# A change to a kernel

A Trainium2 kernel in raw Bass. Each change is traced through the code before it is run; then its result is given, and at the end why.

## The inputs

From the reference program:

~~~python
kernel_name = 'mk_hybrid_d1_jaxref_r4_a3fcd7'
~~~

The reference program's inputs, by name, type and shape:

~~~text
L0_attn_a_hidden_states: float32 [8, 512, 256]
L0_attn_a_Wq: float32 [256, 256]
L0_attn_a_bq: float32 [256]
L0_attn_a_Wk: float32 [256, 256]
L0_attn_a_bk: float32 [256]
L0_attn_a_Wv: float32 [256, 256]
L0_attn_a_bv: float32 [256]
L0_attn_a_Wo: float32 [256, 256]
L0_attn_a_bo: float32 [256]
L0_attn_b_conv_w: float32 [256, 1, 4]
L0_attn_b_conv_b: float32 [256]
L0_attn_b_x_proj_dt_w: float32 [64, 256]
L0_attn_b_dt_proj_w: float32 [256, 64]
L0_attn_b_dt_proj_b: float32 [256]
L0_attn_b_B_proj_w: float32 [16, 256]
L0_attn_b_C_proj_w: float32 [16, 256]
L0_attn_b_A_log: float32 [256, 16]
L0_attn_b_D_param: float32 [256]
L0_ffn_router_w: float32 [256, 8]
L0_ffn_w1: float32 [8, 256, 512]
L0_ffn_w3: float32 [8, 256, 512]
L0_ffn_w2: float32 [8, 512, 256]
~~~

## The kernel

This version passes the check below. Parts that the changes do not touch are left out, as marked.

~~~python
from contextlib import ExitStack
import concourse.bass as bass
from concourse import mybir
F32 = mybir.dt.float32
BF16 = mybir.dt.bfloat16
I32 = mybir.dt.int32
ALU = mybir.AluOpType
ACT = mybir.ActivationFunctionType
AX = mybir.AxisListType
P = 128
B, S, H = 8, 512, 256
NH, HD = 16, 16
T = B * S
NT = T // P
QT = S // P
HC = H // P
E, F = 8, 512
FC = F // P
# ... lines 19 to 23 left out
ROUTED = 2 * T
CAP = T + P
MTILES = ROUTED // P + E - 1
MTILES += MTILES % 2
# ... lines 28 to 34 stand in the diff
BIG = 3.0e38
LN_EXP = 'natural_log_exp_and_others'
MAGIC = 12582912.0
CF_ID, CF_TRI, CF_ONE = 0, P, 2 * P
CF_IOTA = 3 * P
CF_FRESH = CF_IOTA + QT * E
CF_REGION = CF_FRESH + QT * E
CF_PART = CF_REGION + E
CF_TB = CF_PART + 1
CF_N = CF_TB + MTILES * E
CB_ID, CB_MT, CB_MR, CB_SEL = 0, 128, 256, 384
# ... lines 46 to 52 stand in the diff
    mask_r = cb[:, CB_MR:CB_MR + P]
# ... lines 54 to 56 left out
    with ExitStack() as ctx:
        def sb(name, shape, dt=F32):
            return ctx.enter_context(nc.sbuf_tensor(name, shape, dt))
        def ps(name, shape):
            return ctx.enter_context(nc.psum_tensor(name, shape, F32))
        used = []
        def sem(name):
            used.append(sems.enter_context(nc.semaphore(name)))
            return used[-1]
# ... lines 66 to 70 left out
        mv = sb("at_mv", [P, QT, 2])
        lnvar = sb("at_lnvar", [P, QT])
        rstd = sb("at_rstd", [P, QT])
        pause = sb("at_pause", [P, 1])
        xh = sb("at_xh", [P, QT, H])
# ... lines 76 to 94 left out
        w_in = sem("w_in")
# ... lines 96 to 132 left out
        wo_sum = sem("wo_sum")
# ... lines 134 to 162 left out
        block = ctx.enter_context(nc.Block())
        @block.sync
        def _(sp):
# ... lines 166 to 204 left out
            def project(b, par):
                store_parts(b, par)
# ... lines 207 to 219 stand in the diff
                pass
# ... lines 221 to 243 left out
        def _(act):
# ... lines 245 to 283 left out
            def attend(b, par, nxt, more):
                for h in range(NH):
# ... lines 286 to 301 left out
                    if not isinstance(b, int) or b >= 1:
                        if h == 0:
# ... lines 304 to 309 stand in the diff
                        second_part(b + 1)
# ... lines 311 to 314 left out
            nc.scalar.preload_act_table_set(LN_EXP)
            act.wait_ge(w_in, 16 * NW)
# ... lines 317 to 322 stand in the diff
                if isinstance(b, int) and b == 1:
                    dve.wait_ge(x_rest, 16 * len(rest))
# ... lines 325 to 385 left out
            def attend(b, par, nxt, more):
                for h in range(NH):
# ... lines 388 to 396 left out
                    if not isinstance(b, int) or b >= 1:
# ... lines 398 to 403 left out
                        if h == 3:
# ... lines 405 to 410 stand in the diff
                    xb = x[:, bass.ds(QT * b + 2 * n, 2), :]
                    pair = misc[1 - n][:, :].rearrange("p (i e) -> p i e", i=2)
                    nc.vector.tensor_tensor(xb, xb, pair, ALU.add).then_inc(wo_evac, 1)
# ... lines 414 to 427 left out
            dve.wait_ge(wo_sum, 2 * B)
            way.stats(dve, B - 1)
# ... lines 430 to 435 stand in the diff
                pe.wait_ge(xh_ready, b + 1)
# ... lines 437 to 511 left out
            def weigh(b, par, h0):
                pe.wait_ge(exp_done, 3 * (NH * b + h0 + 2))
                if h0 % 4 == 0 and (h0 or not isinstance(b, int) or b >= 1):
                    pe.wait_ge(oT_evac, NH // 4 * b + h0 // 4)
                for kt in range(QT):
                    for h in (h0, h0 + 1):
                        r = slice(HG * (h % 4), HG * (h % 4) + HG)
                        last = nc.tensor.matmul(O[r, kt * P:S], V[par][:, kt, h, :],
                                                probs[h % 4][:, KOFF[kt]:KOFF[kt] + S - kt * P],
                                                start=kt == 0, stop=kt == QT - 1, skip_group_check=True)
                last.then_inc(pv_done, 2)
# ... lines 523 to 601 left out
def normalize_on_act(nc, act, to, x, b, mv, rstd, minus, shift, step, count):
    nc.scalar.activation(minus[:, :], rstd[:, :], ACT.Identity, scale=-1.0).then_inc(step, 1)
    act.wait_ge(step, 2 * count + 1)
    for i in range(QT):
        last = nc.scalar.activation(shift[:, i:i + 1], mv[:, i, 0:1], ACT.Identity, scale=minus[:, i:i + 1])
# ... lines 607 to 632 stand in the diff
        self.ones = cf[:, CF_ONE:CF_ONE + P]
        self.iota = cf[:, CF_IOTA:CF_IOTA + QT * E].rearrange("p (t e) -> p t e", e=E)
        self.fresh = cf[:, CF_FRESH:CF_FRESH + QT * E]
        self.region = cf[:, CF_REGION:CF_REGION + E]
        self.part = cf[:, CF_PART:CF_PART + 1]
        self.tiles = cf[:, CF_TB:CF_TB + MTILES * E].rearrange("p (t e) -> p t e", e=E)
    def begin(self, sems, ctx, turn_banks, logit_bank, xT=None):
        nc = self.nc
        def sb(name, shape, dt=F32):
            return ctx.enter_context(nc.sbuf_tensor(f"{self.tag}_{name}", shape, dt))
        def sem(name):
            self.used.append(sems.enter_context(nc.semaphore(f"{self.tag}_{name}")))
            return self.used[-1]
        self.used = []
        self.turn_banks, self.logit_bank = turn_banks, logit_bank
        self.stats_ = sb("stats", [P, QT, 6])
        self.mv = sb("mv", [P, QT, 2])
        self.lnvar = sb("lnvar", [P, QT])
        self.rstd = sb("rstd", [P, QT])
# ... lines 652 to 658 stand in the diff
        self.hot = [sb(f"hot{c}", [P, QT, E]) for c in range(2)]
        self.tmp = sb("tmp", [P, QT, E])
        self.pick = sb("pick", [P, QT])
        self.both = sb("both", [P, QT, E])
        self.total = sb("total", [P, E, QT])
        self.run = sb("run", [P, E, QT])
        self.place_ = sb("place", [P, QT, E])
        self.slotf = sb("slotf", [P, 2, QT])
        self.slot_now = [sb(f"slot_now{i}", [P, 2, QT], I32) for i in range(2)]
        self.tick = sb("tick", [P, 2])
# ... lines 669 to 677 left out
        self.step = sem("step")
        self.both_ready = sem("both_ready")
# ... lines 680 to 691 stand in the diff
        self.padf = sb("padf", [P, E])
# ... lines 693 to 704 stand in the diff
            last = nc.vector.bn_stats(self.stats_[:, i, :], self.x[:, QT * r + i, :])
# ... lines 706 to 711 left out
    def normalize(self, dve, r, par):
        nc = self.nc
# ... lines 714 to 725 stand in the diff
        def then(ins):
            nonlocal k
            self._then(dve, ins, r, k)
            k += 1
        def over_e(a):
            return a.rearrange("p (t a) -> p t a", a=1).to_broadcast([P, QT, E])
        dve.wait_ge(self.routed, r + 1)
        then(nc.vector.tensor_copy(self.lg[:, :, :], self.logit_bank[:, 0:QT * E].rearrange("p (t e) -> p t e", e=E)))
        for c in range(2):
# ... lines 735 to 739 left out
            if c == 0:
                then(nc.vector.scalar_tensor_tensor(out=self.lg[:, :, :], in0=self.hot[0][:, :, :], scalar=-BIG,
# ... lines 742 to 749 stand in the diff
        def then(ins):
            nonlocal k
            self._then(dve, ins, r, k)
            k += 1
# ... lines 754 to 762 left out
        ins = nc.vector.tensor_tensor(self.place_[:, :, :], self.logit_bank[:, 128:128 + QT * E].rearrange("p (t e) -> p t e", e=E),
                                      self.run[:, :, :].rearrange("p e t -> p t e"), ALU.add)
        ins.then_inc(self.placed, 1)
        dve.wait_ge(self.placed, r + 1)
        for c in range(2):
            then(nc.vector.tensor_tensor(self.tmp[:, :, :], self.hot[c][:, :, :], self.place_[:, :, :], ALU.mult))
# ... lines 769 to 776 stand in the diff
        def then(ins):
            nonlocal done
            done += 1
            ins.then_inc(self.step_end, 1)
            dve.wait_ge(self.step_end, done)
# ... lines 782 to 787 left out
        then(nc.vector.tensor_tensor_scan(self.ends[:, :], self.ones[:, 0:E], self.padded[:, :], 0.0, ALU.mult, ALU.add))
        then(nc.vector.tensor_tensor(self.tcmp[:, :, :], self.tiles,
# ... lines 790 to 814 stand in the diff
        nc.scalar.activation(self.lnvar[:, :], self.mv[:, :, 1], ACT.Ln, bias=self.eps[:, 0:1]).then_inc(self.ln_done, 1)
        act.wait_ge(self.ln_done, r + 1)
        nc.scalar.activation(self.rstd[:, :], self.lnvar[:, :], ACT.Exp, scale=-0.5).then_inc(self.rstd_ready, 1)
# ... lines 818 to 822 left out
    def turned_out(self, act, r):
# ... lines 824 to 832 stand in the diff
            for i in range(QT):
# ... lines 834 to 850 left out
    def start_pool(self, pool):
        for i in range(2):
            self._tick(1).then_inc(self.xh_free, 1)
# ... lines 854 to 859 stand in the diff
                pool.indirect_dma_start(out=self.xs, out_offset=bass.IndirectOffsetOnAxis(ap=self.slot_now[par][:, c, i:i + 1], axis=0),
                                        in_=self.xh[par][:, i, :], in_offset=None).then_inc(self.scattered, 16)
# ... lines 862 to 864 left out
    def finish_sp(self, sp):
        sp.wait_ge(self.pads_ready, 1)
        for e in range(E):
# ... lines 868 to 874 stand in the diff
        def sb(name, shape, dt=F32):
            return ctx.enter_context(nc.sbuf_tensor(f"{tag}_{name}", shape, dt))
        def ps(name, shape):
# ... lines 878 to 884 stand in the diff
        hT = [sb(f"hT{i}", [P, FC, P]) for i in range(2)]
        yo = sb("yo", [P, LB, H])
# ... lines 887 to 890 left out
# ... lines 891 to 896 stand in the diff
# ... lines 897 to 899 left out
# ... lines 900 to 906 stand in the diff
        block = ctx.enter_context(nc.Block())
        @block.sync
        def _(sp):
            for e in range(1, E):
                sp.wait_ge(w_in, 48 * e)
                for w, w_dram in zip(weights, weights_in):
# ... lines 913 to 932 stand in the diff
            def copy_x(t, par):
                act.wait_ge(x_turned, t + 1)
                nc.scalar.copy(xT[par][:, :, :], xT_p[:, 0:HC * P].rearrange("p (c t) -> p c t", c=HC)).then_inc(xT_ready, 1)
            def tile(t, par, more=True):
                act.wait_ge(gate_done, t + 1)
                nc.scalar.activation(gate[par][:, :], gate_p[par][:, :], ACT.Silu).then_inc(silu_done, 1)
                if more:
                    copy_x(t + 1, 1 - par)
                act.wait_ge(h_turned, t + 1)
                nc.scalar.copy(hT[par][:, :, :], hT_p[:, :, :]).then_inc(hT_ready, 1)
            copy_x(0, 0)
            with act.Fori(0, MTILES // 2 - 1) as it:
                for par in range(2):
                    tile(2 * it + par, par)
            tile(MTILES - 2, 0)
# ... lines 948 to 956 stand in the diff
                nc.vector.tensor_tensor(hid[par][:, :], gate[par][:, :], up_p[par][:, :], ALU.mult).then_inc(hid_ready, 1)
# ... lines 958 to 963 stand in the diff
                    gated(LB * it + n, n % 2)
# ... lines 965 to 977 stand in the diff
            def turn_x(t, par, n, round_):
                pe.wait_ge(loaded[n], 16 * (round_ + 1))
# ... lines 980 to 1027 left out
            for t in range(MTILES - LB, MTILES):
                turn_h(t, t % 2)
                if t + 1 < MTILES:
                    gate_up(t + 1, (t + 1) % 2)
# ... lines 1032 to 1084 stand in the diff
    with ExitStack() as ctx:
        def sb(name, shape, dt=F32):
            return ctx.enter_context(nc.sbuf_tensor(f"ma_{name}", shape, dt))
        def ps(name, shape):
            return ctx.enter_context(nc.psum_tensor(f"ma_{name}", shape, F32))
        def sem(name):
            return sems.enter_context(nc.semaphore(f"ma_{name}"))
# ... lines 1092 to 1102 left out
        mv = sb("mv", [P, QT, 2])
        lnvar = sb("lnvar", [P, QT])
        rstd = sb("rstd", [P, QT])
# ... lines 1106 to 1108 left out
        xh = sb("xh", [P, QT, H])
# ... lines 1110 to 1129 left out
        w_in = sem("w_in")
# ... lines 1131 to 1164 left out
        y_ready = sem("y_ready")
# ... lines 1166 to 1172 stand in the diff
                for n in sorted(norm):
# ... lines 1174 to 1190 left out
        block = ctx.enter_context(nc.Block())
# ... lines 1192 to 1197 stand in the diff
            sp.dma_start(wdt2[:, :], d["dt_proj_w"]).then_inc(w_in, 16)
            sp.dma_start(dtb[:, :], d["dt_proj_b"]).then_inc(w_in, 16)
            sp.dma_start(wbc[:, :, :], d["BC_proj_w"].rearrange(by_half, p=P)).then_inc(w_in, 16)
# ... lines 1201 to 1206 stand in the diff
                pool.wait_ge(log_z, b + 1)
# ... lines 1208 to 1227 left out
            def states(b, par, nxt, more):
                for n in range(2):
                    between(n, b, par, nxt, more, {}, prepare)
# ... lines 1231 to 1241 stand in the diff
        def _(act):
            nc.scalar.preload_act_table_set(LN_EXP)
            act.wait_ge(w_in, 16 * NW)
            nc.scalar.activation(A[:, :, :], A[:, :, :], ACT.Exp).then_inc(a_exp, 1)
# ... lines 1246 to 1295 left out
            def states(b, par, nxt, more):
                act.wait_ge(dt_ready, b + 1)
                for n in range(NS):
# ... lines 1299 to 1305 left out
                    if not isinstance(b, int) or b >= 1:
                        if n == 5:
                            way2.inv_std(act, b - 1)
# ... lines 1309 to 1319 stand in the diff
            for i in range(AHEAD):
                nc.vector.memset(dA[i][:, :, 0:1], 0.0)
            dve.wait_ge(w_in, 16 * NW)
            for c in range(HC):
                for k in range(TAPS):
                    nc.vector.tensor_scalar(taps[:, c, k, :], ident, convw[:, c, k:k + 1], None, ALU.mult)
# ... lines 1326 to 1338 stand in the diff
                dve.wait_ge(stat_done, b + 1)
# ... lines 1340 to 1369 left out
            def states(b, par, nxt, more):
                for n in range(NS):
                    if n < NS - 1:
                        drive(b, par, n + 1)
                    read(b, par, n)
# ... lines 1375 to 1386 stand in the diff
                            way2.stats(dve, b - 1)
                        if n == 14:
# ... lines 1389 to 1394 stand in the diff
                if not isinstance(b, int) or b >= 1:
# ... lines 1396 to 1402 left out
                for c in range(HC):
                    dve.wait_ge(y_turned, HC * b + c + 1)
                    xb = x[:, bass.ds(QT * b, QT), c * P:(c + 1) * P]
                    nc.vector.tensor_tensor(xb, xb, pp[c][:, :].rearrange("p (i e) -> p i e", i=QT), ALU.add).then_inc(y_added, 1)
            way2.start_dve(dve)
            schedule(dve, norm, {}, start, states)
            dve.wait_ge(y_added, HC * B)
# ... lines 1410 to 1415 stand in the diff
                pe.wait_ge(xh_ready, b + 1)
                if not isinstance(b, int) or b >= 2:
                    pe.wait_ge(y_added, HC * (b - 1))
# ... lines 1419 to 1507 left out
            pe.wait_ge(y_added, HC * B)
# ... lines 1509 to 1515 stand in the diff
        w1 = sb("w1", [P, E, HC, F])
        w3 = sb("w3", [P, E, HC, F])
        w2 = sb("w2", [P, E, FC, H])
        w_in = sems.enter_context(nc.semaphore(f"{tag}_w_in"))
        way.end(ctx)
        with nc.Block() as block:
# ... lines 1522 to 1570 stand in the diff
            way1 = router(keep1, "f1", pool_dmas[0])
            way2 = router(keep2, "f2", pool_dmas[1])
            with nc.Block() as block:
                @block.sync
                def _(sp):
                    for way in (way1, way2):
                        sp.dma_start(way.router[:, :, :], ffn_in[0].rearrange("(c p) e -> p c e", p=P)).then_inc(way.router_in, 16)
# ... lines 1578 to 1593 stand in the diff
    cf[:, CF_ID:CF_ID + P] = np.eye(P)
    cf[:, CF_TRI:CF_TRI + P] = i[:, None] < i[None, :]
    cf[:, CF_ONE:CF_ONE + P] = 1
    cf[:, CF_IOTA:CF_IOTA + QT * E] = np.tile(np.arange(E) - E, QT)
# ... lines 1598 to 1601 left out
    cb = np.zeros((P, CB_N), bf16)
# ... lines 1603 to 1621 left out
    cf, cb = _tables(_np, _ml.bfloat16)
# ... lines 1623 to 1638 left out
    cf_in, cb_in = dram("cf", cf), dram("cb", cb)
    attention_in = {k: dram(k, v) for k, v in attention.items()}
    mamba_in = {k: dram(k, v) for k, v in mamba.items()}
    ffn_in = [dram(k, v) for k, v in ffn.items()]
# ... lines 1643 to 1646 left out
~~~

## The check

Each version is built for the chip and then run in the instruction-level simulator with its race detector on. The run must end, and the outputs must be finite and agree with the reference within bounds. A version can fail by a data race, a semaphore race, a deadlock, NaN or inf, wrong values, a read of memory that it has not written, or a refusal by the build. The simulator fills memory that was never written with NaN and refuses most reads of bytes that still belong to an earlier tile.

## Change 1, to the kernel above

~~~diff
--- before.py
+++ after.py
@@ -28,7 +28,8 @@
 SPARE = MTILES - ROUTED // P
 ROWS = E * CAP + SPARE * P
 LB = 4
-RB = 8
+ROW_ID, ROW_W = H, H + 1
+HX = H + 1 + E
 NS, RANK, TAPS = 16, 64, 4
 BCR = 2 * NS
 MASKED = -1e30
@@ -46,7 +47,7 @@
 CB_N = CB_SEL + BCR * P
 def rows(v, n):
     return v.rearrange("(a n) -> a n", a=1).to_broadcast([P, n])
-def build_attention(nc, sems, x, cf, cb, d, eps, way, rest, x_rest):
+def build_attention(nc, sems, x, cf, cb, d, eps, way, rest, x_rest, x_kept, kept):
     ident = cf[:, CF_ID:CF_ID + P]
     ident_b = cb[:, CB_ID:CB_ID + P]
     mask_t = cb[:, CB_MT:CB_MT + P]
@@ -207,13 +208,22 @@
                 stack(b, par)
             def values(b, par):
                 pass
+            def keep(b):
+                done = 2 * (b + 1)
+                sp.compute_val(done)
+                sp.wait_ge(wo_sum, done)
+                sp.dma_start(x_kept[:, bass.ds(QT * b, QT), :], x[:, bass.ds(QT * b, QT), :]).then_inc(kept, 16)
             def attend(b, par, nxt, more):
+                if not isinstance(b, int) or b >= 1:
+                    keep(b - 1)
                 if nxt:
                     maxima(b + 1, 1 - par)
                 if more:
                     store_parts(b + 2, par)
                     stack(b + 2, par)
             schedule(sp, norm, project, values, maxima, attend)
+            keep(B - 1)
+            sp.wait_ge(kept, 16 * B)
         @block.gpsimd
         def _(pool):
             def norm(b):
@@ -304,6 +314,8 @@
                             way.inv_std(act, b - 1)
                         if h == 2:
                             way.turned_out(act, b - 1)
+                        if h == 4:
+                            way.ratios(act, b - 1)
                     if nxt and h == MAXIMA_SLOT:
                         first_part(b + 1)
                     if nxt and h == MAXIMA_SLOT + 1:
@@ -317,6 +329,7 @@
             schedule(act, norm, project, values, maxima, attend)
             way.inv_std(act, B - 1)
             way.turned_out(act, B - 1)
+            way.ratios(act, B - 1)
         @block.vector
         def _(dve):
             def norm_stats(b):
@@ -405,6 +418,7 @@
                             way.choose(dve, b - 1)
                         if h == 4:
                             way.place(dve, b - 1, 1 - par)
+                            way.weigh(dve, b - 1, 1 - par)
                 group(b, NH // 4 - 1)
                 for n in range(2):
                     dve.wait_ge(wo_psum, 2 * b + n + 1)
@@ -430,6 +444,7 @@
             way.normalize(dve, B - 1, (B - 1) % 2)
             way.choose(dve, B - 1)
             way.place(dve, B - 1, (B - 1) % 2)
+            way.weigh(dve, B - 1, (B - 1) % 2)
         @block.tensor
         def _(pe):
             def turn_tokens(b):
@@ -607,26 +622,23 @@
     last.then_inc(step, 1)
     act.wait_ge(step, 2 * count + 2)
     for i in range(QT):
-        last = nc.scalar.activation(to[:, i, :], x[:, QT * b + i, :], ACT.Identity, scale=rstd[:, i:i + 1],
+        last = nc.scalar.activation(to[:, i, 0:H], x[:, QT * b + i, :], ACT.Identity, scale=rstd[:, i:i + 1],
                                     bias=shift[:, i:i + 1])
     return last
 class Router:
-    CHOOSE, PLACE = 12, 9
+    CHOOSE, PLACE, WEIGH = 12, 9, 5
     def __init__(self, nc, keep_sems, keep, tag, x, cf, eps, zero, xs, scattered):
         def sb(name, shape, dt=F32):
             return keep.enter_context(nc.sbuf_tensor(f"{tag}_{name}", shape, dt))
         self.tag, self.zero, self.scattered = tag, zero, scattered
         self.router = sb("router", [P, HC, E])
-        self.slots = [sb(f"slots{c}", [P, NT], I32) for c in range(2)]
-        self.weights = [sb(f"weights{c}", [P, NT]) for c in range(2)]
         self.tile_expert = sb("tile_expert", [P, MTILES], I32)
         self.tile_row = sb("tile_row", [P, MTILES], I32)
         self.free = sb("free", [P, E])
-        self.slotr = sb("slotr", [P, 2, NT])
-        self.gap = sb("gap", [P, NT])
-        self.router_in, self.step_end, self.pads_ready, self.pads_in, self.gap_ready, self.ratio_ready = (
+        self.tile_expert_f = sb("tile_expert_f", [P, MTILES])
+        self.router_in, self.step_end, self.pads_ready, self.pads_in = (
             keep_sems.enter_context(nc.semaphore(f"{tag}_{name}"))
-            for name in ("router_in", "step_end", "pads_ready", "pads_in", "gap_ready", "ratio_ready"))
+            for name in ("router_in", "step_end", "pads_ready", "pads_in"))
         self.nc, self.x, self.eps, self.xs = nc, x, eps, xs
         self.ident = cf[:, CF_ID:CF_ID + P]
         self.earlier = cf[:, CF_TRI:CF_TRI + P]
@@ -652,7 +664,10 @@
         self.pause = sb("pause", [P, 1])
         self.minus = sb("minus", [P, QT])
         self.shift = sb("shift", [P, QT])
-        self.xh = [sb(f"xh{i}", [P, QT, H]) for i in range(2)]
+        self.xh = [sb(f"xh{i}", [P, QT, HX]) for i in range(2)]
+        self.gap = sb("gap", [P, QT])
+        self.ratio = sb("ratio", [P, QT])
+        self.share = [sb(f"share{c}", [P, QT]) for c in range(2)]
         self.xT = sb("xT", [P, HC, S]) if xT is None else xT
         self.lg = sb("lg", [P, QT, E])
         self.top = [sb(f"top{c}", [P, QT]) for c in range(2)]
@@ -680,12 +695,14 @@
         self.counted = sem("counted")
         self.placed = sem("placed")
         self.slot_ready = sem("slot_ready")
+        self.gap_ready = sem("gap_ready")
+        self.ratio_ready = sem("ratio_ready")
+        self.row_ready = sem("row_ready")
         self.xh_free = sem("xh_free")
     def end(self, ctx):
         nc = self.nc
         def sb(name, shape, dt=F32):
             return ctx.enter_context(nc.sbuf_tensor(f"{self.tag}_{name}", shape, dt))
-        self.gap1 = sb("gap1", [P, NT])
         self.padded = sb("padded", [P, E])
         self.ends = sb("ends", [P, E])
         self.delta = sb("delta", [P, E])
@@ -693,12 +710,16 @@
         self.pads = sb("pads", [P, E], I32)
         self.tcmp = sb("tcmp", [P, MTILES, E])
         self.tsum = sb("tsum", [P, MTILES])
-        self.cmp = sb("cmp", [P, 2, NT, E - 1])
-        self.less = sb("less", [P, 2, NT])
+        self.is_expert = sb("is_expert", [P, MTILES, E])
     def start_dve(self, dve):
         nc = self.nc
         nc.vector.tensor_copy(self.free[:, :], self.region).then_inc(self.step_end, 1)
         dve.wait_ge(self.step_end, 1)
+        for i in range(2):
+            for t in range(QT):
+                nc.vector.tensor_scalar(self.xh[i][:, t, ROW_ID:ROW_ID + 1], self.part, float((QT * (i - 2) + t) * P), None,
+                                        ALU.add).then_inc(self.row_ready, 1)
+        dve.wait_ge(self.row_ready, 2 * QT)
     def stats(self, dve, r):
         nc = self.nc
         for i in range(QT):
@@ -714,12 +735,12 @@
         dve.wait_ge(self.rstd_ready, r + 1)
         dve.wait_ge(self.xh_free, r + 1)
         for i in range(QT):
-            last = nc.vector.tensor_scalar(self.xh[par][:, i, :], self.x[:, QT * r + i, :], self.mv[:, i, 0:1],
+            last = nc.vector.tensor_scalar(self.xh[par][:, i, 0:H], self.x[:, QT * r + i, :], self.mv[:, i, 0:1],
                                            self.rstd[:, i:i + 1], ALU.subtract, ALU.mult)
         last.then_inc(self.xh_ready, 1)
     def _then(self, dve, ins, r, k):
         ins.then_inc(self.step, 1)
-        dve.wait_ge(self.step, (self.CHOOSE + self.PLACE) * r + k + 1)
+        dve.wait_ge(self.step, (self.CHOOSE + self.PLACE + self.WEIGH) * r + k + 1)
     def choose(self, dve, r):
         nc = self.nc
         k = 0
@@ -742,8 +763,7 @@
                                                     in1=self.lg[:, :, :], op0=ALU.mult, op1=ALU.add))
         assert k == self.CHOOSE
         nc.vector.tensor_tensor(self.both[:, :, :], self.hot[0][:, :, :], self.hot[1][:, :, :], ALU.add).then_inc(self.both_ready, 1)
-        nc.vector.tensor_tensor(self.gap[:, bass.ds(QT * r, QT)], self.top[1][:, :], self.top[0][:, :],
-                                ALU.subtract).then_inc(self.gap_ready, 1)
+        nc.vector.tensor_tensor(self.gap[:, :], self.top[1][:, :], self.top[0][:, :], ALU.subtract).then_inc(self.gap_ready, 1)
     def place(self, dve, r, par):
         nc = self.nc
         k = self.CHOOSE
@@ -769,8 +789,26 @@
             then(nc.vector.tensor_reduce(self.slotf[:, c, :], self.tmp[:, :, :], AX.X, ALU.add))
         assert k == self.CHOOSE + self.PLACE
         nc.vector.tensor_copy(self.slot_now[par][:, :, :], self.slotf[:, :, :]).then_inc(self.slot_ready, 1)
-        for c in range(2):
-            nc.vector.tensor_scalar(self.slotr[:, c, bass.ds(QT * r, QT)], self.slotf[:, c, :], 0.0, None, ALU.add)
+    def weigh(self, dve, r, par):
+        nc = self.nc
+        k = self.CHOOSE + self.PLACE
+        def then(ins):
+            nonlocal k
+            self._then(dve, ins, r, k)
+            k += 1
+        def over_e(a):
+            return a.rearrange("p (t a) -> p t a", a=1).to_broadcast([P, QT, E])
+        row_id = self.xh[par][:, :, ROW_ID:ROW_ID + 1]
+        row_w = self.xh[par][:, :, ROW_W:ROW_W + E]
+        dve.wait_ge(self.ratio_ready, r + 1)
+        then(nc.vector.tensor_scalar(self.gap[:, :], self.ratio[:, :], 1.0, None, ALU.add))
+        then(nc.vector.reciprocal(self.share[0][:, :], self.gap[:, :]))
+        then(nc.vector.tensor_tensor(self.share[1][:, :], self.ratio[:, :], self.share[0][:, :], ALU.mult))
+        then(nc.vector.tensor_tensor(row_w, self.hot[0][:, :, :], over_e(self.share[0][:, :]), ALU.mult))
+        then(nc.vector.tensor_tensor(self.tmp[:, :, :], self.hot[1][:, :, :], over_e(self.share[1][:, :]), ALU.mult))
+        assert k == self.CHOOSE + self.PLACE + self.WEIGH
+        nc.vector.tensor_scalar(row_id, row_id, float(2 * QT * P), None, ALU.add).then_inc(self.row_ready, 1)
+        nc.vector.tensor_tensor(row_w, row_w, self.tmp[:, :, :], ALU.add).then_inc(self.row_ready, 1)
     def finish_dve(self, dve):
         nc = self.nc
         done = 1
@@ -790,25 +828,17 @@
                                      self.ends[:, :].rearrange("p (a e) -> p a e", a=1).to_broadcast([P, MTILES, E]), ALU.is_ge))
         then(nc.vector.tensor_reduce(self.tsum[:, :], self.tcmp[:, :, :], AX.X, ALU.add))
         then(nc.vector.tensor_scalar(self.tile_expert[:, :], self.tsum[:, :], float(E - 1), None, ALU.min))
+        then(nc.vector.tensor_scalar(self.tile_expert_f[:, :], self.tsum[:, :], float(E - 1), -float(E), ALU.min, ALU.add))
+        then(nc.vector.tensor_tensor(self.is_expert[:, :, :], self.iota[:, 0:1, :].to_broadcast([P, MTILES, E]),
+                                     self.tile_expert_f[:, :].rearrange("p (t a) -> p t a", a=1).to_broadcast([P, MTILES, E]),
+                                     ALU.is_equal))
         then(nc.vector.tensor_scalar(self.delta[:, :], self.padded[:, :], -1.0, float(CAP), ALU.mult, ALU.add))
-        shape = [P, 2, NT, E - 1]
-        then(nc.vector.tensor_tensor(self.cmp[:, :, :, :], self.slotr[:, :, :].rearrange("p c (t a) -> p c t a", a=1).to_broadcast(shape),
-                                     self.region[:, 1:E].rearrange("p (a b e) -> p a b e", a=1, b=1).to_broadcast(shape), ALU.is_ge))
-        then(nc.vector.tensor_tensor(self.cmp[:, :, :, :], self.cmp[:, :, :, :],
-                                     self.delta[:, 0:E - 1].rearrange("p (a b e) -> p a b e", a=1, b=1).to_broadcast(shape), ALU.mult))
-        then(nc.vector.tensor_reduce(self.less[:, :, :], self.cmp[:, :, :, :], AX.X, ALU.add))
-        for c in range(2):
-            then(nc.vector.tensor_tensor(self.slots[c][:, :], self.slotr[:, c, :], self.less[:, c, :], ALU.subtract))
         then(nc.vector.scalar_tensor_tensor(out=self.delta[:, E - 1:E], in0=self.ends[:, E - 1:E], scalar=-float(ROUTED),
                                             in1=self.delta[:, E - 1:E], op0=ALU.add, op1=ALU.add))
         then(nc.vector.tensor_tensor(self.tcmp[:, :, :], self.tcmp[:, :, :],
                                      self.delta[:, :].rearrange("p (a e) -> p a e", a=1).to_broadcast([P, MTILES, E]), ALU.mult))
         then(nc.vector.tensor_reduce(self.tsum[:, :], self.tcmp[:, :, :], AX.X, ALU.add))
         then(nc.vector.tensor_tensor(self.tile_row[:, :], self.tsum[:, :], self.tiles[:, :, 0], ALU.add))
-        dve.wait_ge(self.ratio_ready, 1)
-        then(nc.vector.tensor_scalar(self.gap1[:, :], self.gap[:, :], 1.0, None, ALU.add))
-        then(nc.vector.reciprocal(self.weights[0][:, :], self.gap1[:, :]))
-        then(nc.vector.tensor_tensor(self.weights[1][:, :], self.gap[:, :], self.weights[0][:, :], ALU.mult))
     def inv_std(self, act, r):
         nc = self.nc
         act.wait_ge(self.var_ready, r + 1)
@@ -824,9 +854,9 @@
         for c in range(HC):
             act.wait_ge(self.turned, HC * r + c + 1)
             self.nc.scalar.copy(self.xT[:, c, :], self.turn_banks[c][:, :]).then_inc(self.xT_ready, 1)
-    def finish_act(self, act):
-        act.wait_ge(self.gap_ready, B)
-        self.nc.scalar.activation(self.gap[:, :], self.gap[:, :], ACT.Exp).then_inc(self.ratio_ready, 1)
+    def ratios(self, act, r):
+        act.wait_ge(self.gap_ready, r + 1)
+        self.nc.scalar.activation(self.ratio[:, :], self.gap[:, :], ACT.Exp).then_inc(self.ratio_ready, 1)
     def turn(self, pe, r, par):
         pe.wait_ge(self.xh_ready, r + 1)
         for c in range(HC):
@@ -854,6 +884,7 @@
             pool.wait_ge(self.xh_free, i + 1)
     def scatter(self, pool, r, par):
         pool.wait_ge(self.slot_ready, r + 1)
+        pool.wait_ge(self.row_ready, 2 * QT + 2 * (r + 1))
         self._tick(0)
         for c in range(2):
             for i in range(QT):
@@ -868,7 +899,7 @@
             row = sp.value_load(self.pads[0:1, e:e + 1], min_val=0, max_val=E * CAP - P)
             sp.dma_start(self.xs[bass.ds(row, P), :], self.zero[:, 0, :]).then_inc(self.pads_in, 16)
         sp.wait_ge(self.pads_in, 16 * E)
-def build_experts(nc, sems, tag, cf, weights, weights_in, w_in, xs, ys, tile_expert, tile_row, stored):
+def build_experts(nc, sems, tag, cf, weights, weights_in, w_in, xs, total, tile_expert, tile_row, is_expert, stored):
     ident = cf[:, CF_ID:CF_ID + P]
     w1, w3, w2 = weights
     with ExitStack() as ctx:
@@ -878,7 +909,10 @@
             return ctx.enter_context(nc.psum_tensor(f"{tag}_{name}", shape, F32))
         def sem(name):
             return sems.enter_context(nc.semaphore(f"{tag}_{name}"))
-        xin = sb("xin", [P, LB, H])
+        xin = sb("xin", [P, LB, HX])
+        row_w = sb("row_w", [P, LB, E])
+        row_share = sb("row_share", [P, LB])
+        row_id = sb("row_id", [P, LB], I32)
         xT = [sb(f"exT{i}", [P, HC, P]) for i in range(2)]
         gate = [sb(f"gate{i}", [P, F]) for i in range(2)]
         hid = [sb(f"hid{i}", [P, F]) for i in range(2)]
@@ -891,6 +925,8 @@
         out_p = [ps(f"out_p{i}", [P, 512]) for i in range(2)]
         loaded = [sem(f"loaded{i}") for i in range(LB)]
         x_turned = sem("ex_x_turned")
+        row_read = sem("ex_row_read")
+        row_known = sem("ex_row_known")
         xT_ready = sem("ex_xT_ready")
         gate_done = sem("ex_gate_done")
         up_done = sem("ex_up_done")
@@ -900,7 +936,6 @@
         hT_ready = sem("ex_hT_ready")
         out_done = sem("ex_out_done")
         y_ready = sem("ex_y_ready")
-        ys_t = ys.rearrange("(t p) h -> t p h", p=P)
         def rows_of(eng, m, t):
             row = eng.value_load(tile_row[0:1, bass.ds(t, 1)], min_val=0, max_val=ROWS - P)
             return m[bass.ds(row, P), :]
@@ -913,20 +948,31 @@
                     sp.dma_start(w[:, e], w_dram[e].rearrange("(c p) f -> p c f", p=P)).then_inc(w_in, 16)
         @block.gpsimd
         def _(pool):
+            def add_rows(t, n):
+                pool.wait_ge(y_ready, t + 1)
+                pool.indirect_dma_start(out=total, out_offset=bass.IndirectOffsetOnAxis(ap=row_id[:, n:n + 1], axis=0),
+                                        in_=yo[:, n, :], in_offset=None, bounds_check=T - 1, oob_is_err=False,
+                                        compute_op=ALU.add).then_inc(stored[n], 16)
+            def settled(round_, n):
+                pool.wait_ge(stored[n], 16 * (round_ + 1))
             for n in range(LB):
                 pool.dma_start(xin[:, n, :], rows_of(pool, xs, n)).then_inc(loaded[n], 16)
-            with pool.Fori(0, MTILES // LB - 1) as it:
+            def turn_over(t, n, round_, before):
+                pool.wait_ge(x_turned, t + 1)
+                pool.wait_ge(row_read, t + 1)
+                pool.dma_start(xin[:, n, :], rows_of(pool, xs, t + LB)).then_inc(loaded[n], 16)
+                if before is not None:
+                    settled(before, (n - 1) % LB)
+                add_rows(t, n)
+            for n in range(LB):
+                turn_over(n, n, 0, 0 if n else None)
+            with pool.Fori(1, MTILES // LB - 1) as it:
                 for n in range(LB):
-                    pool.wait_ge(x_turned, LB * it + n + 1)
-                    pool.dma_start(xin[:, n, :], rows_of(pool, xs, LB * it + n + LB)).then_inc(loaded[n], 16)
-                    pool.wait_ge(y_ready, LB * it + n + 1)
-                    pool.dma_start(ys_t[LB * it + n], yo[:, n, :]).then_inc(stored[n], 16)
+                    turn_over(LB * it + n, n, it, it if n else it - 1)
             for n in range(LB):
-                t = MTILES - LB + n
-                pool.wait_ge(y_ready, t + 1)
-                pool.dma_start(ys_t[t], yo[:, n, :]).then_inc(stored[n], 16)
-            for n in range(LB):
-                pool.wait_ge(stored[n], 16 * (MTILES // LB))
+                settled(MTILES // LB - 1 if n else MTILES // LB - 2, (n - 1) % LB)
+                add_rows(MTILES - LB + n, n)
+            settled(MTILES // LB - 1, LB - 1)
         @block.scalar
         def _(act):
             nc.scalar.preload_act_table(ACT.Silu)
@@ -948,9 +994,17 @@
             tile(MTILES - 1, 1, more=False)
         @block.vector
         def _(dve):
+            def known(t, n, round_):
+                dve.wait_ge(loaded[n], 16 * (round_ + 1))
+                e = is_expert[:, bass.ds(t, 1), :].rearrange("p t e -> p (t e)")
+                nc.vector.tensor_copy(row_id[:, n:n + 1], xin[:, n, ROW_ID:ROW_ID + 1])
+                nc.vector.tensor_tensor(row_w[:, n, :], xin[:, n, ROW_W:ROW_W + E], e, ALU.mult).then_inc(row_read, 1)
+                dve.wait_ge(row_read, t + 1)
+                nc.vector.tensor_reduce(row_share[:, n:n + 1], row_w[:, n, :], AX.X, ALU.add).then_inc(row_known, 1)
             def put_out(it, t, par, n):
                 dve.wait_ge(out_done, t + 1)
-                nc.vector.tensor_copy(yo[:, n, :], out_p[par][:, 0:H]).then_inc(y_ready, 1)
+                dve.wait_ge(row_known, t + 1)
+                nc.vector.tensor_scalar(yo[:, n, :], out_p[par][:, 0:H], row_share[:, n:n + 1], None, ALU.mult).then_inc(y_ready, 1)
             def gated(t, par):
                 dve.wait_ge(up_done, t + 1)
                 dve.wait_ge(silu_done, t + 1)
@@ -958,6 +1012,7 @@
             gated(0, 0)
             for n in range(1, LB):
                 gated(n, n % 2)
+                known(n - 1, n - 1, 0)
                 put_out(0, n - 1, (n - 1) % 2, n - 1)
             def round_(it):
                 for n in range(LB):
@@ -965,13 +1020,17 @@
                     m = (n - 1) % LB
                     if n:
                         dve.wait_ge(stored[m], 16 * it)
-                    elif not isinstance(it, int):
-                        dve.wait_ge(stored[m], 16 * (it - 1))
+                        known(LB * it + n - 1, m, it)
+                    else:
+                        if not isinstance(it, int):
+                            dve.wait_ge(stored[m], 16 * (it - 1))
+                        known(LB * it + n - 1, m, it - 1)
                     put_out(it, LB * it + n - 1, m % 2, m)
             round_(1)
             with dve.Fori(2, MTILES // LB) as it:
                 round_(it)
             dve.wait_ge(stored[LB - 1], 16 * (MTILES // LB - 1))
+            known(MTILES - 1, LB - 1, MTILES // LB - 1)
             put_out(0, MTILES - 1, (MTILES - 1) % 2, LB - 1)
         @block.tensor
         def _(pe):
@@ -1032,53 +1091,7 @@
                 if t + 2 < MTILES:
                     turn_x(t + 2, t % 2, (t + 2) % LB, (t + 2) // LB)
                 down(t, t % 2)
-class Gather:
-    def __init__(self, nc, sems, ctx, tag, x, ys, way, fetched):
-        self.nc, self.x, self.ys, self.way, self.fetched = nc, x, ys, way, fetched
-        self.got = ctx.enter_context(nc.sbuf_tensor(f"{tag}_got", [P, RB, 2, H], F32))
-        self.first = sems.enter_context(nc.semaphore(f"{tag}_first"))
-        self.added = sems.enter_context(nc.semaphore(f"{tag}_added"))
-    def fetch(self, pool, tiles):
-        for t in tiles:
-            if t >= RB:
-                pool.wait_ge(self.added, t - RB + 1)
-            for c in range(2):
-                pool.indirect_dma_start(out=self.got[:, t % RB, c, :], out_offset=None, in_=self.ys,
-                                        in_offset=bass.IndirectOffsetOnAxis(ap=self.way.slots[c][:, t:t + 1], axis=0)
-                                        ).then_inc(self.fetched[t % RB], 16)
-    def settle(self, pool, tiles):
-        for n in range(RB):
-            pool.wait_ge(self.fetched[n], 32 * len(range(n, tiles, RB)))
-    def add(self, dve, tiles):
-        for t in tiles:
-            dve.wait_ge(self.fetched[t % RB], 32 * (t // RB + 1))
-            self.nc.vector.scalar_tensor_tensor(out=self.x[:, t, :], in0=self.got[:, t % RB, 0, :],
-                                                scalar=self.way.weights[0][:, t:t + 1], in1=self.x[:, t, :],
-                                                op0=ALU.mult, op1=ALU.add).then_inc(self.first, 1)
-        for t in tiles:
-            dve.wait_ge(self.first, t + 1)
-            self.nc.vector.scalar_tensor_tensor(out=self.x[:, t, :], in0=self.got[:, t % RB, 1, :],
-                                                scalar=self.way.weights[1][:, t:t + 1], in1=self.x[:, t, :],
-                                                op0=ALU.mult, op1=ALU.add).then_inc(self.added, 1)
-def build_combine(nc, sems, tag, x, ys, way, fetched, out):
-    with ExitStack() as ctx:
-        gather = Gather(nc, sems, ctx, tag, x, ys, way, fetched)
-        written = sems.enter_context(nc.semaphore(f"{tag}_written"))
-        block = ctx.enter_context(nc.Block())
-        @block.gpsimd
-        def _(pool):
-            gather.fetch(pool, range(NT))
-        @block.vector
-        def _(dve):
-            for t in range(NT):
-                gather.add(dve, [t])
-        @block.sync
-        def _(sp):
-            for t in range(0, NT, 2):
-                sp.wait_ge(gather.added, t + 2)
-                sp.dma_start(out[:, t:t + 2, :], x[:, t:t + 2, :]).then_inc(written, 16)
-            sp.wait_ge(written, 16 * (NT // 2))
-def build_mamba(nc, sems, x, cf, cb_in, d, eps, ys, way1, fetched, way2):
+def build_mamba(nc, sems, x, cf, cb_in, d, eps, x_kept, back, way2, x_out, kept):
     ident = cf[:, CF_ID:CF_ID + P]
     AHEAD = 4
     ones = cf[:, CF_ONE:CF_ONE + 1].rearrange("p (a t) -> p a t", a=1).to_broadcast([P, HC, S])
@@ -1166,7 +1179,6 @@
         y_turned = sem("y_turned")
         y_added = sem("y_added")
         NW = 9
-        gather = Gather(nc, sems, ctx, "f1", x, ys, way1, fetched)
         way2.begin(sems, ctx, pp, pp[0])
         def schedule(eng, norm, prepare, start, states):
             for b in range(2):
@@ -1192,6 +1204,8 @@
         @block.sync
         def _(sp):
             by_half = "(c p) n -> p c n"
+            for i in range(2):
+                sp.dma_start(x[:, QT * i:QT * i + QT, :], x_kept[:, QT * i:QT * i + QT, :]).then_inc(back[i], 16)
             sp.dma_start(convw[:, :, :], d["conv_w"].rearrange(by_half, p=P)).then_inc(w_in, 16)
             sp.dma_start(convb[:, :], d["conv_b"]).then_inc(w_in, 16)
             sp.dma_start(wdt[:, :, :], d["x_proj_dt_w"].rearrange(by_half, p=P)).then_inc(w_in, 16)
@@ -1201,6 +1215,15 @@
             sp.dma_start(A[:, :, :], d["A_log"].rearrange(by_half, p=P)).then_inc(w_in, 16)
             sp.dma_start(D[:, :], d["D_param"]).then_inc(w_in, 16)
             sp.dma_start(spread[:, :], cb_in[0:SPLITS * BCR, CB_SEL:CB_N]).then_inc(w_in, 16)
+            def keep(b):
+                done = HC * (b + 1)
+                sp.compute_val(done)
+                sp.wait_ge(y_added, done)
+                sp.dma_start(x_out[:, bass.ds(QT * b, QT), :], x[:, bass.ds(QT * b, QT), :]).then_inc(kept, 16)
+            sp.dma_start(x[:, 2 * QT:, :], x_kept[:, 2 * QT:, :]).then_inc(back[2], 16)
+            with sp.Fori(0, B) as b:
+                keep(b)
+            sp.wait_ge(kept, 16 * B)
         @block.gpsimd
         def _(pool):
             def soft(b, par):
@@ -1231,11 +1254,8 @@
                 if not isinstance(b, int) or b >= 1:
                     way2.scatter(pool, b - 1, 1 - par)
             way2.start_pool(pool)
-            gather.fetch(pool, range(2 * QT))
-            gather.settle(pool, 2 * QT)
             def start():
-                gather.fetch(pool, range(2 * QT, NT))
-                gather.settle(pool, NT)
+                pass
             schedule(pool, {}, prepare, start, states)
             way2.scatter(pool, B - 1, (B - 1) % 2)
         @block.scalar
@@ -1309,11 +1329,14 @@
                             way2.normalize_by_act(act, b - 1, 1 - par)
                         if n == 13:
                             way2.turned_out(act, b - 1)
+                        if n == 14:
+                            way2.ratios(act, b - 1)
             act.wait_ge(setup, 1)
             schedule(act, norm, prepare, lambda: None, states)
             way2.inv_std(act, B - 1)
             way2.normalize_by_act(act, B - 1, (B - 1) % 2)
             way2.turned_out(act, B - 1)
+            way2.ratios(act, B - 1)
         @block.vector
         def _(dve):
             nc.vector.memset(xp[:, :, 0:TAPS - 1], 0.0)
@@ -1326,13 +1349,10 @@
             dve.wait_ge(a_exp, 1)
             nc.vector.tensor_scalar(A[:, :, :], A[:, :, :], -1.0, None, ALU.mult).then_inc(setup, 1)
             def norm_stats(b, par):
-                if isinstance(b, int) and b < 2:
-                    gather.add(dve, range(QT * b, QT * b + QT))
-                    dve.wait_ge(gather.added, QT * b + QT)
-                    if b:
+                if isinstance(b, int) and b <= 2:
+                    dve.wait_ge(back[b], 16)
+                    if b == 1:
                         dve.wait_ge(xh_ready, b)
-                if isinstance(b, int) and b == 2:
-                    dve.wait_ge(gather.added, NT - 2)
                 for i in range(QT):
                     last = nc.vector.bn_stats(stats[:, i, :], x[:, QT * b + i, :])
                 last.then_inc(stat_done, 1)
@@ -1375,12 +1395,7 @@
                     if n < NS - 1:
                         scan(b, par, n + 1)
                     between(n, b, par, nxt, more, norm, {})
-                    if isinstance(b, int) and b == 0:
-                        if n < 12:
-                            gather.add(dve, range(2 * QT + 2 * n, 2 * QT + 2 * n + 2))
-                        else:
-                            dve.wait_ge(gather.added, NT)
-                    else:
+                    if not isinstance(b, int) or b >= 1:
                         if n == 3:
                             dve.wait_ge(y_added, HC * b)
                             nc.vector.memset(pause[:, :], 0.0)
@@ -1389,6 +1404,7 @@
                             way2.choose(dve, b - 1)
                         if n == 15:
                             way2.place(dve, b - 1, 1 - par)
+                            way2.weigh(dve, b - 1, 1 - par)
                 if nxt:
                     drive(b + 1, 1 - par, 0)
                 dve.wait_ge(summed, NS * (b + 1))
@@ -1410,6 +1426,7 @@
             way2.stats(dve, B - 1)
             way2.choose(dve, B - 1)
             way2.place(dve, B - 1, (B - 1) % 2)
+            way2.weigh(dve, B - 1, (B - 1) % 2)
         @block.tensor
         def _(pe):
             def turn(b, par):
@@ -1509,7 +1526,7 @@
             way2.turn(pe, B - 1, (B - 1) % 2)
             way2.logits(pe, B - 1)
             way2.count(pe, B - 1)
-def build_ffn(nc, sems, tag, cf, weights_in, xs, ys, way, stored):
+def build_ffn(nc, sems, tag, cf, weights_in, xs, total, way, stored):
     with ExitStack() as ctx:
         def sb(name, shape):
             return ctx.enter_context(nc.sbuf_tensor(f"{tag}_{name}", shape, F32))
@@ -1522,49 +1539,54 @@
             @block.vector
             def _(dve):
                 way.finish_dve(dve)
-            @block.scalar
-            def _(act):
-                nc.scalar.preload_act_table_set(LN_EXP)
-                way.finish_act(act)
             @block.sync
             def _(sp):
                 for w, w_dram in zip((w1, w3, w2), weights_in[1:]):
                     sp.dma_start(w[:, 0], w_dram[0].rearrange("(c p) f -> p c f", p=P)).then_inc(w_in, 16)
                 way.finish_sp(sp)
-        build_experts(nc, sems, tag, cf, (w1, w3, w2), weights_in[1:], w_in, xs, ys, way.tile_expert, way.tile_row, stored)
+        build_experts(nc, sems, tag, cf, (w1, w3, w2), weights_in[1:], w_in, xs, total, way.tile_expert, way.tile_row,
+                      way.is_expert, stored)
 def build_layers(nc, hidden, cf_in, cb_in, attention_in, mamba_in, ffn_in, out):
     token_major = "(t p) h -> p t h"
     x_in = hidden.rearrange("b s h -> (b s) h").rearrange(token_major, p=P)
     x_out = out.rearrange("b s h -> (b s) h").rearrange(token_major, p=P)
-    xs = nc.dram_tensor("expert_rows_in", [ROWS, H], F32).ap()
-    ys = nc.dram_tensor("expert_rows_out", [MTILES * P, H], F32).ap()
+    xs = nc.dram_tensor("expert_rows", [ROWS, HX], F32).ap()
+    total = nc.dram_tensor("after_ffn", [T, H], F32).ap()
+    x_kept = total.rearrange(token_major, p=P)
+    out_rows = out.rearrange("b s h -> (b s) h")
     with ExitStack() as sems, ExitStack() as ctx:
         x = ctx.enter_context(nc.sbuf_tensor("x", [P, NT, H], F32))
         cf = ctx.enter_context(nc.sbuf_tensor("cf", [P, CF_N], F32))
         cb = ctx.enter_context(nc.sbuf_tensor("cb", [P, CB_SEL], BF16))
         eps = ctx.enter_context(nc.sbuf_tensor("eps", [P, 1], F32))
-        zero = ctx.enter_context(nc.sbuf_tensor("zero", [P, 1, H], F32))
+        zero = ctx.enter_context(nc.sbuf_tensor("zero", [P, 1, HX], F32))
         x_rest = sems.enter_context(nc.semaphore("x_rest"))
         x_loaded = sems.enter_context(nc.semaphore("x_loaded"))
         zeroed = sems.enter_context(nc.semaphore("zeroed"))
         cleared = sems.enter_context(nc.semaphore("cleared"))
         pool_dmas = [(sems.enter_context(nc.semaphore(f"scattered_{tag}")),
                       [sems.enter_context(nc.semaphore(f"stored_{tag}_{i}")) for i in range(LB)],
-                      [sems.enter_context(nc.semaphore(f"fetched_{tag}_{i}")) for i in range(RB)]) for tag in ("f1", "f2")]
+                      sems.enter_context(nc.semaphore(f"kept_{tag}"))) for tag in ("f1", "f2")]
+        back = [sems.enter_context(nc.semaphore(f"back_{i}")) for i in range(3)]
+        part_in = sems.enter_context(nc.semaphore("part_in"))
         with nc.Block() as block:
             @block.sync
             def _(sp):
-                sp.dma_start(cf[:, :], cf_in).then_inc(x_loaded, 16)
+                sp.dma_start(cf[:, :], cf_in).then_inc(part_in, 16)
                 sp.dma_start(x[:, 0:QT, :], x_in[:, 0:QT, :]).then_inc(x_loaded, 16)
                 sp.dma_start(cb[:, 0:CB_SEL], cb_in[:, 0:CB_SEL]).then_inc(x_loaded, 16)
-                sp.wait_ge(zeroed, 1)
+                sp.wait_ge(zeroed, 2)
                 sp.dma_start(xs[E * CAP:ROWS].rearrange(token_major, p=P),
-                             zero[:, :, :].to_broadcast([P, SPARE, H])).then_inc(cleared, 16)
-                sp.wait_ge(x_loaded, 48)
+                             zero[:, :, :].to_broadcast([P, SPARE, HX])).then_inc(cleared, 16)
+                sp.wait_ge(x_loaded, 32)
             @block.vector
             def _(dve):
                 nc.vector.memset(eps[:, :], EPS)
                 nc.vector.memset(zero[:, :, :], 0.0).then_inc(zeroed, 1)
+                dve.wait_ge(part_in, 16)
+                dve.wait_ge(zeroed, 1)
+                nc.vector.tensor_scalar(zero[:, 0, ROW_ID:ROW_ID + 1], cf[:, CF_PART:CF_PART + 1], float(T), None,
+                                        ALU.add).then_inc(zeroed, 1)
         def router(keep, tag, pool_dmas):
             return Router(nc, sems, keep, tag, x, cf, eps, zero, xs, pool_dmas[0])
         with ExitStack() as keep1, ExitStack() as keep2:
@@ -1578,16 +1600,16 @@
                     sp.wait_ge(cleared, 16)
             with ExitStack() as attention_sems:
                 rest = [(x[:, QT:2 * QT, :], x_in[:, QT:2 * QT, :]), (x[:, 2 * QT:, :], x_in[:, 2 * QT:, :])]
-                used = build_attention(nc, attention_sems, x, cf, cb, attention_in, eps, way1, rest, x_rest)
+                used = build_attention(nc, attention_sems, x, cf, cb, attention_in, eps, way1, rest, x_rest, x_kept,
+                                       pool_dmas[0][2])
                 with nc.Block() as block:
                     @block.gpsimd
                     def _(pool):
                         for s in used:
                             pool.sem_clear(s)
-            build_ffn(nc, sems, "f1", cf, ffn_in, xs, ys, way1, pool_dmas[0][1])
-            build_mamba(nc, sems, x, cf, cb_in, mamba_in, eps, ys, way1, pool_dmas[0][2], way2)
-            build_ffn(nc, sems, "f2", cf, ffn_in, xs, ys, way2, pool_dmas[1][1])
-            build_combine(nc, sems, "f2", x, ys, way2, pool_dmas[1][2], x_out)
+            build_ffn(nc, sems, "f1", cf, ffn_in, xs, total, way1, pool_dmas[0][1])
+            build_mamba(nc, sems, x, cf, cb_in, mamba_in, eps, x_kept, back, way2, x_out, pool_dmas[1][2])
+            build_ffn(nc, sems, "f2", cf, ffn_in, xs, out_rows, way2, pool_dmas[1][1])
 def _tables(np, bf16):
     i = np.arange(P)
     cf = np.zeros((P, CF_N), np.float32)
~~~

### Trace

1. Hunks in diff order.
- Constants: RB goes; ROW_ID=256, ROW_W=257, HX=265.
- Attention SP: `keep` stores x to `x_kept` on `kept`. ACT gains `ratios` at h==4, DVE gains `weigh` at h==4, and both gain tails.
- `normalize_on_act`: destination becomes 0:H.
- Router: xh widens to HX; gap, ratio and share are per round; semaphores gap_ready, ratio_ready, row_ready; `is_expert`; slots and weights go; `start_dve` seeds row ids; scatter waits on row_ready.
- Experts: xin is HX wide; row_w, row_share, row_id; row_read and row_known; the output is an accumulating indirect DMA into `total`.
- Gather and combine are removed. Mamba reloads x on back[0..2] and stores x_out on `kept`; ACT gets `ratios` at n==14, DVE gets `weigh` at n==15.
- build_ffn and build_layers: xs is HX wide, `zero` carries id T+p, part_in is added, zeroed reaches 2.

2. Setup. SP waits `zeroed` 2. DVE increments at the memset, waits part_in 16 and zeroed 1, then writes the id column and increments. The other x_loaded DMAs total 32, and SP waits 32. Every byte of zero[P,1,265] is written before `xs[E*CAP:ROWS]` is filled. Closed.

3. Are the row ids right? The seed is part + (4(i-2)+t)*128, and each `weigh` adds 1024. Round 0, i=0 gives 128t+p; round 1, i=1 gives 512+128t+p; round 7 uses i=1 after four additions: -512+4096=3584, which is 7*512. row_ready gets 8 seeds plus 2 per round, and scatter waits 8+2(r+1). Reuse of xh[par] passes through xh_free, xh_ready and routed, so the id update cannot overtake the older scatter. Closed.

4. Step counting in Router: `_then` now strides 12+9+5=26, and `weigh` has five `then` calls starting at k=21. ACT reads gap after gap_ready, and `weigh` overwrites it after ratio_ready r+1. The next ratio write needs the next choose, which follows `weigh` on DVE. `gap` and `share` are separated by step waits, one of the cures that the Trainium skill's Vector engine page gives for same-engine reads after writes. Closed.

5. Expert selection: iota holds e-8, tile_expert_f is min(tsum,7)-8, and equality marks the expert. MTILES is 64+7=71, rounded to 72; LB=4 gives 18 rounds. Pad and spare rows carry ids T..T+127, above bounds_check T-1, with oob_is_err=False. Ids within one tile are distinct, since a token chooses two different experts. The Trainium skill's DMA page says an accumulate must wait for an earlier DMA on the same bytes. Tile 0 has none before it; tile 1 settles stored[0]>=16; round `it`, n=0 settles stored[3]>=16*it; the last round n=0 settles stored[3]>=272, its seventeen stores; the end settles 288. Ordered.

6. Slot reuse in experts: known(LB*it+n-1) for n>0 follows stored[m]>=16*it, and for n=0 follows 16*(it-1) when `it` is dynamic. At it=1, n=0 it touches slot 3 for the first time. The xin reload waits x_turned and row_read t+1. Can pool's row_read wait starve PE? known(t) needs gated(t+1), whose input was loaded by turn_over(t-3). Tile 0: gated(1) uses an initial load. The last tile waits loaded[3]>=288, its eighteenth load. No cycle.

7. Attention `keep(b-1)` waits wo_sum 2b; DVE's own tail waits the same semaphore at 2*B before stats. Its increments are in omitted lines. In attend(b), SP had already issued maxima(b) and store_parts(b+1) in attend(b-1), so the new wait precedes no work shown as needed by round b-1. `kept` is waited only at 128.

8. Attention `ratios`: ACT at h==4 waits for DVE choose(b-1), which sits before `if h == 4`, at or after h==3. DVE's h==4 then waits ratio_ready. Exact dependencies between heads are omitted; nothing printed makes a loop.

9. Mamba x reload: back[0], back[1], back[2] are each one DMA. norm_stats waits back[b] for b=0,1,2, and later b is covered by back[2]. The y additions and `keep` follow y_added 2(b+1). Removing the gather takes its own additions and waits together. Closed.

10. Mamba `ratios`: can ACT block on something DVE reaches only after more ACT work? ACT runs `act.wait_ge(dt_ready, b + 1)`, then `for n in range(NS):`. At n==14 for b>=1 it now runs `act.wait_ge(self.gap_ready, r + 1)` with r=b-1. gap_ready is incremented only at the end of `choose`.

11. DVE iteration n first runs `drive(b, par, n + 1)`, `read(b, par, n)`, `scan(b, par, n + 1)`, then between, then the router work. `way2.choose(dve, b - 1)` stands under `if n == 14:`, so scan 15 comes before it. The decays dA live in AHEAD=4 buffers. The ACT lines that fill them (1299 to 1305) are omitted, but ACT waits dt_ready for b immediately before a loop over all 16 n, with no separate prologue there, which indicates that iteration n makes decay n. Decay 15 would then be issued in ACT's n==15.

12. First affected trip, b=1: ACT has issued decays 0..14 and, at n==14, waits gap_ready 1. DVE at n==14 reaches scan 15 and needs decay 15. ACT cannot issue it, since its queue is in order. DVE never reaches choose(0), so gap_ready stays 0. Four buffers do not help, because the missing item is issued after the wait.

13. Test against earlier placements: stats at DVE n==3 follows scan 4, and ACT's inv_std waits for it at n==5, after decay 4. That pair fits the same reading and is safe. turned_out at n==13 waits on PE, fed by ACT's own normalize, not on DVE choose at 14. The new wait is the only shown one at the same index as its DVE producer. For b=0 the router branch is skipped, so the stall starts at b=1.

14. Weighing: id arithmetic, accumulate ordering and reload close. The n==14 wait forms a cycle between ACT and DVE on every schedule, subject only to the omitted decay lines. The forecast is a hang in Mamba.

Verdict before the run: it deadlocks (chance of passing: 17 in 100).

### Result

The version deadlocked.

~~~text
DeadlockException: Deadlock detected!
simulate(): machine quiescent with 20 timeline(s) still parked — deadlock:
  Core 0: DVE waits for ACT, ACT waits for DVE.
  The program has branches, so an instruction said to be still to come may never run.
  Core 0: DVE is stuck at I-11343 (TensorScalarPtr, kernel.py:1378): ma_dA_ready (Sem236) is 31 and must be >= 32. ACT I-10060 (Activation, kernel.py:1323) adds 1 on each pass of its loop, and ACT is stuck in that loop at I-10288; 79 more instructions would add to it.
  Core 0: ACT is stuck at I-10288 (Activation, kernel.py:859): f2_gap_ready (Sem186) is 0 and must be >= 1. DVE I-11396
~~~

## Trying a fix

Step 12 found it. DVE's `ma_dA_ready` is 31 against 32, so decay 15 of b=1 is missing; ACT is held by `f2_gap_ready`, 0 against 1, in the added `ratios`. The text is cut after I-11396. The wait must follow decay 15.

~~~diff
--- before.py
+++ after.py
@@ -1330,5 +1330,5 @@
                         if n == 13:
                             way2.turned_out(act, b - 1)
-                        if n == 14:
+                        if n == 15:
                             way2.ratios(act, b - 1)
             act.wait_ge(setup, 1)
~~~

At n == 15 ACT issues the thirty-second increment before it waits, so DVE can finish scan 15, run `choose` and raise `gap_ready`. DVE asks for the ratio only in `weigh`, after `place` at its own n == 15. No count changes. The risk left is an omitted dependency of `choose`, through PE, on later ACT work, or wrong values in the second expert stage, which the deadlock kept from running; its code repeats the first. Chance of passing: 83 in 100.

The patched version passed the check.

The run confirms that the deadlock is gone and that the outputs, the second expert stage included, pass the check; the patched version was not run on a chip. The patch cures the fault: the wait now stands behind decay 15, and no part of the change is given up. Calling `ratios` after ACT's loop over n would also place it there; that was not run.

## Why change 1 failed

The rule comes from the code and the message: one engine's stream runs in order, so an increment behind a blocked wait cannot arrive if the other engine needs it before it can signal.

Before the change ACT waited on `f2_gap_ready` only in `finish_act`, in the block after the Mamba loop, so no decay stood behind that wait.

A chip would hang too (not run): the Trainium skill calls the ScalarE and VectorE queues strict FIFO, and its hang page names unsatisfiable semaphore waits as a cause.

The trace in hindsight. The forecast of the trace was right, and steps 10 to 12 decided it. Step 11 inferred from `dt_ready` standing directly before the loop that pass n makes decay n. Those lines are left out; the count in the message bears the inference out, with the decay ahead of the router block. Step 7 rested partly on left-out lines. Step 5's "Tile 0 has none before it" holds of accumulates only: the `keep` DMAs wrote the same rows earlier, and the wait for `kept` at 128 settles them. Step 9 is wrong that the y additions follow `y_added`: they wait on `y_turned` and raise `y_added`, and `keep` waits on it. The failing run stopped in Mamba, before the second expert stage, and compared no outputs, so it left open the closing on accumulate order for the second expert stage and the closing on row ids. The patched version ran both expert stages and passed, which agrees with those closings.

To carry over. When a wait on another engine is added, check whether that engine, before it signals, needs anything that the waiter issues only after the wait. In a lookahead loop this can be the waiter's output for n + 1, needed before the signal at index n.
